# A change to a kernel

A Trainium2 kernel in raw Bass. Each change is traced through the code before it is run; then its result is given, and at the end why.

## The inputs

From the reference program:

~~~python
kernel_name = 'mk_dlrm_tower_d1_rec_r8_1a981c'
~~~

The reference program's inputs, by name, type and shape:

~~~text
dense_ctx: float32 [2048, 16]
ids: int32 [2048, 40]
tbl_0: float32 [125000, 32]
tbl_1: float32 [1000, 32]
tbl_2: float32 [12500, 32]
tbl_3: float32 [12500, 32]
tbl_4: float32 [1000, 32]
tbl_5: float32 [12500, 32]
tbl_6: float32 [12500, 32]
tbl_7: float32 [12500, 32]
tbl_8: float32 [1000, 32]
tbl_9: float32 [1250, 32]
tbl_10: float32 [12500, 32]
tbl_11: float32 [1250, 32]
tbl_12: float32 [1250, 32]
tbl_13: float32 [12500, 32]
tbl_14: float32 [1250, 32]
tbl_15: float32 [125000, 32]
tbl_16: float32 [125000, 32]
tbl_17: float32 [1000, 32]
tbl_18: float32 [1000, 32]
tbl_19: float32 [1000, 32]
tbl_20: float32 [12500, 32]
tbl_21: float32 [1250, 32]
tbl_22: float32 [125000, 32]
tbl_23: float32 [12500, 32]
tbl_24: float32 [1250, 32]
tbl_25: float32 [125000, 32]
tbl_26: float32 [125000, 32]
tbl_27: float32 [1000, 32]
tbl_28: float32 [12500, 32]
tbl_29: float32 [1000, 32]
tbl_30: float32 [1000, 32]
tbl_31: float32 [1000, 32]
tbl_32: float32 [1250, 32]
tbl_33: float32 [1250, 32]
tbl_34: float32 [1000, 32]
tbl_35: float32 [1250, 32]
tbl_36: float32 [1250, 32]
tbl_37: float32 [12500, 32]
tbl_38: float32 [1000, 32]
tbl_39: float32 [1250, 32]
W_top1: float32 [796, 512]
b_top1: float32 [512]
W_top2: float32 [512, 256]
b_top2: float32 [256]
W_top3: float32 [256, 1]
L0_rec_W: float32 [780, 32, 32]
~~~

## The kernel

This version passes the check below. Lines that stand in the diff are not repeated here, as marked.

~~~python
from contextlib import ExitStack
import numpy as np
import concourse.bass as bass
from concourse import mybir
P = 128
B = 2048
F = 40
D = 32
NS = 4
N = B // NS
NT = N // P
GS = P // D
NG = F // GS
OHG = 2
GG = NG - OHG
PV = 125
SLOT = 4
SPT = D // SLOT
STEPS = [(gs, gd) for gs in range(NG) for gd in range(gs + 1)]
ROW = [g * (g + 1) // 2 for g in range(NG + 1)]
PAIRED = [j for j, (gs, gd) in enumerate(STEPS) if gs != gd]
NQ = len(PAIRED)
KT = (len(STEPS) + SPT - 1) // SPT
# ... lines 24 to 29 stand in the diff
WR = 5
# ... lines 31 to 54 stand in the diff
          w_parts, out):
    kts = [vocab[g * GS] // PV for g in range(OHG)]
    KTM = max(kts)
    OHSTEPS = sum(kts)
    assert all(v == kts[i // GS] * PV for i, v in enumerate(vocab[:OHG * GS]))
    with ExitStack() as ctx:
        def sb(name, shape, dt):
            return ctx.enter_context(nc.sbuf_tensor(name, shape, dt))
        def sem(name):
            return ctx.enter_context(nc.semaphore(name))
        ring = ctx.enter_context(nc.psum_tensor("ring", [P, RING, 2, N], F32))
        zbank = ctx.enter_context(nc.psum_tensor("zbank", [P, N], F32))
# ... lines 67 to 75 stand in the diff
        con = sb("con", [P, consts.shape[1]], F32)
        enat = sb("enat", [P, GG, NT, P], F32)
        eT = sb("eT", [P, NG, N], F32)
        idx = sb("idx", [P, GG, NT, GS], I32)
        idraw = sb("idraw", [P, OHG * GS * B // P], I32)
        idhalf = sb("idhalf", [P, OHG * GS * B // P], F16)
        idb = sb("idb", [P, OHG, GS, N], F16)
# ... lines 83 to 89 stand in the diff
        yrow = sb("yrow", [1, N], F32)
        dense = sb("dense", [DENSE, N], F32)
        def stage(g):
            return h1[:].rearrange("p k n -> p (k n)")[0:PV, (g % 2) * GS * KTM * D:(g % 2 + 1) * GS * KTM * D]\
                .rearrange("p (f k d) -> p f k d", f=GS, d=D)
        def rest(g):
# ... lines 96 to 106 stand in the diff
        vcol = [con[:, c0 + g * KTM:c0 + (g + 1) * KTM] for g in range(OHG)]
        ident = con[:, c0 + OHG * KTM:c0 + OHG * KTM + P]
        b1c, b2c, w3c = vec[:, 0:4], vec[:, 4:6], vec[:, 6:8]
        idraw_in = sem("idraw_in")
        idhalf_ready = sem("idhalf_ready")
        idhalf_out = sem("idhalf_out")
        con_in = sem("con_in")
        vec_in = sem("vec_in")
        wraw_in = [sem(f"wraw_in{c}") for c in range(NWC)]
        w_hi = sem("w_hi")
        w_lo = sem("w_lo")
# ... lines 118 to 125 stand in the diff
        part_hi = sem("part_hi")
        part_rest = sem("part_rest")
        part_mid = sem("part_mid")
        part_lo = sem("part_lo")
        idb_in = [sem(f"idb_in{g}") for g in range(OHG)]
        idx_in = [sem(f"idx_in{g}") for g in range(GG)]
        gathered = [sem(f"gathered{g}") for g in range(GG)]
        dense_in = sem("dense_in")
        hot_ready = sem("hot_ready")
        hot_used = sem("hot_used")
# ... lines 136 to 147 stand in the diff
        block = ctx.enter_context(nc.Block())
# ... lines 149 to 217 stand in the diff
                                out=enat[:, g, t, f * D:(f + 1) * D], out_offset=None,
                                in_=tables[(OHG + g) * GS + f],
                                in_offset=bass.IndirectOffsetOnAxis(ap=idx[:, g, t, f:f + 1], axis=0),
                            ).then_inc(gathered[g], 16)
            gather_slice(0)
            with pool.Fori(1, NS) as s:
                gather_slice(s)
        @block.vector
        def _(dve):
            def split_tables(g):
                dve.wait_ge(part_hi, g + 1)
                if g:
                    dve.wait_ge(part_lo, g)
                nc.vector.tensor_tensor(rest(g), stage(g), tsplit[g][0:PV, 0], ALU.subtract).then_inc(part_rest, 1)
# ... lines 232 to 303 stand in the diff
                    nc.scalar.activation(h1[:, t], src, ACT.Relu, bias=b1c[:, t:t + 1]).then_inc(mlp_ev, 1)
                elif t < NM - 1:
                    m = t - H1 // P
                    nc.scalar.activation(h2[:, m], src, ACT.Relu, bias=b2c[:, m:m + 1]).then_inc(mlp_ev, 1)
                else:
                    nc.scalar.activation(yrow[:], src[0:1], ACT.Copy).then_inc(mlp_ev, 1)
# ... lines 310 to 347 stand in the diff
                if g >= 2:
                    act.wait_ge(part_rest, g - 1)
                for f in range(GS):
                    act.dma_start(stage(g)[:, f], tables[g * GS + f].rearrange("(p k) d -> p k d", k=kts[g]))\
                       .then_inc(table_in[g], 16)
                if g >= 1:
                    split_parts = [g - 1] if g < OHG - 1 else [g - 1, g]
                else:
                    split_parts = []
                for q in split_parts:
                    act.wait_ge(table_in[q], 16 * GS)
# ... lines 359 to 440 stand in the diff
                pick = sel[:, SELW - D - m * SLOT:SELW - m * SLOT]
                if m == 0 and (k or not is_first(s)):
                    pe.wait_ge(z_ev, s * KT + k)
                in_tile = range(k * SPT, j)
                last = z_tile_done(j) is not None
                if last and k == KT - 1:
# ... lines 447 to 453 stand in the diff
                u = UOFF[j]
                if gs != gd:
                    for h in range(2):
                        pe.wait_ge(multiplied, s * NU + u + h + 1)
                        for i in range(2):
                            a = 2 * h + i
                            fresh = m == 0 or (a >= 2 and all(STEPS[q][0] == STEPS[q][1] for q in in_tile))
                            mm = nc.tensor.matmul(zbank[a * D:(a + 1) * D], pick, prod[:, (u + h) % PR, i],
                                                  start=fresh, stop=last, skip_group_check=True)
                        mm.then_inc(reduced, 1)
                else:
                    pe.wait_ge(multiplied, s * NU + u + 1)
                    for i, rows in enumerate((P, 2 * D)):
                        mm = nc.tensor.matmul(zbank[i * D:(i + 1) * D], pick[0:rows], prod[0:rows, u % PR, i],
                                              start=(m == 0), stop=last, skip_group_check=True)
                    mm.then_inc(reduced, 1)
# ... lines 470 to 476 stand in the diff
                        pe.wait_ge(mlp_ev, s * NM + H1 // P)
                    m = t - H1 // P
                    w, x = w2s[:, k, m * P:(m + 1) * P], h1[:, k]
                else:
                    if k == 0:
                        pe.wait_ge(mlp_ev, s * NM + NM - 1)
                    w, x, dst = w3c[:, k:k + 1], h2[:, k], dst[0:1]
# ... lines 484 to 521 stand in the diff
                if t >= RING:
                    pe.wait_ge(mlp_ev, (NS - 1) * NM + t - RING + 1)
                for k in range(MLP_K[t]):
                    mlp(NS - 1, t, k, ring[:, t % RING, 0])
def field_order(vocab):
    small = sorted((f for f in range(F) if vocab[f] % PV == 0), key=lambda f: (vocab[f], f))[:OHG * GS]
    return small + [f for f in range(F) if f not in small]
def pair_index(i, j):
    return i * (2 * F - i - 1) // 2 + (j - i - 1)
def lay_out_pairs(W, order):
    def mat(src, dst):
        return W[pair_index(src, dst)] if src < dst else W[pair_index(dst, src)].T
    pairs = np.empty((GS, D, NQ, GS, D), W.dtype)
    own = np.empty((GS, D, NG, 2, D), W.dtype)
    for a in range(GS):
        for q, j in enumerate(PAIRED):
            gs, gd = STEPS[j]
            for b in range(GS):
                pairs[a, :, q, b] = mat(order[gs * GS + a], order[gd * GS + b])
# ... lines 541 to 547 stand in the diff
        k, m = j // SPT, j % SPT
        for a in range(GS):
            for q in range(GS):
                if gs != gd:
                    pair = (order[gs * GS + a], order[gd * GS + q])
                elif a == 0 or (a == 1 and q < 2):
                    pair = (order[gs * GS + (q + 1 + a) % GS], order[gs * GS + q])
                else:
                    continue
                rows[a * D + m * SLOT + q, k] = pair_index(min(pair), max(pair))
    for a in range(GS):
        for r in range(SLOT):
            rows[a * D + (SPT - 1) * SLOT + r, KT - 1] = F * (F - 1) // 2 + a * SLOT + r
    return rows
def constants(kts):
    KTM = max(kts)
    sel = np.zeros((P, SELW), np.float32)
    sel[np.arange(P), SELW - D + np.arange(P) // D] = 1
    dsel = np.zeros((P, GS * D), np.float32)
    for r in range(DENSE):
        dsel[r, (r // SLOT) * D + (SPT - 1) * SLOT + r % SLOT] = 1
    vcol = np.zeros((P, len(kts), KTM), np.float32)
    for g, k in enumerate(kts):
        vcol[:, g, :k] = np.arange(P)[:, None] * k + np.arange(k)
    return np.concatenate([sel, dsel, vcol.reshape(P, -1), np.eye(P, dtype=np.float32)], axis=1)
def kernel(dense_ctx, ids, W_top1, b_top1, W_top2, b_top2, W_top3, L0_rec_W, **tables):
    import numpy as _np
    import concourse.bacc as _bacc
    from concourse import mybir as _mybir
    from concourse.bass_utils import run_bass_kernel_spmd as _run
    tabs = [_np.asarray(tables[f"tbl_{f}"]) for f in range(F)]
    order = field_order([t.shape[0] for t in tabs])
    vocab = [tabs[f].shape[0] for f in order]
    kts = [vocab[g * GS] // PV for g in range(OHG)]
    idT = _np.asarray(ids).T[order]
    noh = OHG * GS
    w_pairs, w_own = lay_out_pairs(_np.asarray(L0_rec_W), order)
    arrays = {
        "ids_oh": idT[:noh].reshape(P, -1),
        "ids_g": idT[noh:].reshape(GG, GS, NS, NT, P).transpose(2, 4, 0, 3, 1),
        "ctxT": _np.asarray(dense_ctx).reshape(NS, N, DENSE).transpose(0, 2, 1),
        "w_pairs": w_pairs,
        "w_own": w_own,
        "w1": _np.asarray(W_top1)[top_rows(order)],
        "w2": _np.asarray(W_top2).reshape(H1 // P, P, H2).transpose(1, 0, 2),
        "vecs": _np.concatenate([_np.asarray(x).reshape(-1, P).T for x in (b_top1, b_top2, W_top3)], axis=1),
        "consts": constants(kts),
    }
    for i, f in enumerate(order):
        arrays[f"table{i}"] = tabs[f]
    arrays = {k: _np.ascontiguousarray(v) for k, v in arrays.items()}
    nc = _bacc.Bacc("TRN2", target_bir_lowering=False, num_devices=1)
# ... lines 600 to 606 stand in the diff
    r = _run(nc, [arrays], core_ids=[0])
    return r.results[0]["y"].reshape(B, 1)
~~~

## The check

Each version is built for the chip and then run in the instruction-level simulator with its race detector on. The run must end, and the outputs must be finite and agree with the reference within bounds. A version can fail by a data race, a semaphore race, a deadlock, NaN or inf, wrong values, a read of memory that it has not written, or a refusal by the build. The simulator fills memory that was never written with NaN and refuses most reads of bytes that still belong to an earlier tile.

## Change 1, to the kernel above

~~~diff
--- before.py
+++ after.py
@@ -24,6 +24,7 @@
 UNITS = [2 if gs != gd else 1 for gs, gd in STEPS]
 UOFF = [sum(UNITS[:j]) for j in range(len(STEPS) + 1)]
 NU = UOFF[-1]
+LAST = len(STEPS) - 1
 H1, H2 = 512, 256
 RING = 3
 PR = 4
@@ -31,24 +32,37 @@
 WC = 4
 NWC = (NQ + WC - 1) // WC
 STAGES = 3
-LEAD = 4
-OR = 6
+SR = 3
+ZC = 3
+OR = 4
 DENSE = 16
 SELW = D + (SPT - 1) * SLOT
 ALU = mybir.AluOpType
 ACT = mybir.ActivationFunctionType
 F32, F32R, BF16, F16, I32 = (mybir.dt.float32, mybir.dt.float32r, mybir.dt.bfloat16, mybir.dt.float16,
                              mybir.dt.int32)
-MLP_AT = [(6, 11), (11, 17), (17, 24), (24, 32), (32, 36), (36, 41), (42, 46)]
+EARLY = 3
+LOOKUP_AT = [(41, 46), (47, 51)]
+TAKE_AT = [46, 50]
+EARLY_TURN_AT = {2: 52}
+TURN_AT = {3: 1, 4: 4, 5: 9, 6: 15, 7: 22, 8: 30, 9: 38}
+MLP_AT = [(4, 9), (9, 15), (15, 22), (22, 30), (30, 34), (34, 38), (39, 41)]
 MLP_K = [KT] * (H1 // P) + [H1 // P] * (H2 // P) + [H2 // P]
 NM = len(MLP_K)
+ZCOPY_AT = 33
 def mlp_at(j):
     return [(t, k) for t, (a, b) in enumerate(MLP_AT) for k in range(MLP_K[t])
             if a + k * (b - a) // MLP_K[t] == j]
-def turn_at(j):
-    return next((g for g in range(OHG, NG) if turn_step(g) == j), None)
-def turn_step(g):
-    return max(ROW[g] - LEAD, 0)
+def lookups_at(j, kts):
+    return [(g, k) for g, (a, b) in enumerate(LOOKUP_AT) for k in range(kts[g]) if a + k * (b - a) // kts[g] == j]
+def group_at(table, j):
+    return next((g for g, step in table.items() if step == j), None)
+def ring_slot(u):
+    return 1 if u == NU - 1 else u % RING
+def unit_before(u):
+    return next(v for v in range(u - 1, -NU, -1) if ring_slot(v % NU) == ring_slot(u))
+def row_before(g):
+    return (0, g - SR) if g > SR else (1, g - SR + NG - 1)
 def z_tile_done(j):
     return j // SPT if j % SPT == SPT - 1 or j == len(STEPS) - 1 else None
 def build(nc, vocab, ids_oh, ids_g, ctxT, w_pairs, w_own, w1, w2, vecs, consts, tables, scratch,
@@ -67,9 +81,9 @@
         misc = ctx.enter_context(nc.psum_tensor("misc", [P, N], F32))
         wst = sb("wst", [P, WR, GS, P], F32R)
         wown = sb("wown", [P, NG, 2, D], F32)
-        stack = sb("stack", [P, 2, GS, N], F32R)
+        stack = sb("stack", [P, SR, GS, N], F32R)
         ehi = sb("ehi", [P, N], F32R)
-        elo = sb("elo", [P, N], F32R)
+        elo = sb("elo", [P, 2, N], F32R)
         w1s = sb("w1s", [P, KT, H1], F32)
         w2s = sb("w2s", [P, H1 // P, H2], F32)
         vec = sb("vec", [P, 8], F32)
@@ -83,7 +97,7 @@
         hot = sb("hot", [P, OR, GS, N], BF16)
         tsplit = [sb(f"tsplit{g}", [P, 3, GS, kts[g], D], BF16) for g in range(OHG)]
         prod = sb("prod", [P, PR, 2, N], F32)
-        zcur = sb("zcur", [P, KT, N], F32)
+        zcur = sb("zcur", [P, ZC, N], F32)
         zprev = sb("zprev", [P, KT, N], F32)
         h1 = sb("h1", [P, H1 // P, N], F32)
         h2 = sb("h2", [P, H2 // P, N], F32)
@@ -96,11 +110,11 @@
             return h2[:].rearrange("p k n -> p (k n)")[0:PV, 0:GS * KTM * D].rearrange("p (f k d) -> p f k d", f=GS, d=D)
         def w_raw(c):
             i = c % (2 * PR)
-            return prod[:, i // 2, i % 2, 0:P * w_steps(c)]
+            return prod[0:w_rows(c), i // 2, i % 2]
         def w_part(c, part):
-            return zprev[:, part * STAGES + c % STAGES, 0:P * w_steps(c)]
-        def w_steps(c):
-            return min(WC, NQ - c * WC)
+            return zprev[0:w_rows(c), part * STAGES + c % STAGES]
+        def w_rows(c):
+            return min(WC, NQ - c * WC) * D
         sel = con[:, 0:SELW]
         dsel = con[0:DENSE, SELW:SELW + GS * D]
         c0 = SELW + GS * D
@@ -118,8 +132,9 @@
         w_out = [sem(f"w_out{c}") for c in range(NWC)]
         w_in = [sem(f"w_in{i}") for i in range(WR)]
         wown_in = sem("wown_in")
-        stack_in = [sem("stack_in_even"), sem("stack_in_odd")]
         elo_ready = sem("elo_ready")
+        lo_in = sem("lo_in")
+        stack_in = [sem(f"stack_in{i}") for i in range(SR)]
         w1_in = sem("w1_in")
         w2_in = sem("w2_in")
         table_in = [sem(f"table_in{g}") for g in range(OHG)]
@@ -136,12 +151,13 @@
         turned = sem("turned")
         mlp_ready = sem("mlp_ready")
         et_ready = sem("et_ready")
+        taken = sem("taken")
         mlp_ev = sem("mlp_ev")
         u_ready = sem("u_ready")
         multiplied = sem("multiplied")
         reduced = sem("reduced")
         z_ev = sem("z_ev")
-        zprev_ready = sem("zprev_ready")
+        z_moved = sem("z_moved")
         y_stored = sem("y_stored")
         pool_passed = sem("pool_passed")
         pe_passed = sem("pe_passed")
@@ -149,69 +165,81 @@
         def is_first(s):
             return isinstance(s, int) and s == 0
         def stacks(s, g):
-            each = 16 * 4 * GS
-            return s * (each * len(range(2 - g % 2, NG, 2))) + each * ((g - 1) // 2 + 1)
+            return 32 * (s * ((NG - 1) // SR) + (g - 1) // SR + 1)
         def wait_apart(eng, s, value, passed):
             eng.wait_ge(s, value)
             eng.sem_inc(passed, 1)
         @block.sync
         def _(sp):
-            sp.dma_start(idraw[:], ids_oh).then_inc(idraw_in, 16)
-            sp.dma_start(con[:], consts).then_inc(con_in, 16)
             def load_raw(c):
-                sp.dma_start(w_raw(c), w_pairs[:, c * WC * P:c * WC * P + w_steps(c) * P]).then_inc(wraw_in[c], 16)
-            for c in range(min(2 * PR, NWC)):
-                load_raw(c)
-            sp.wait_ge(idhalf_ready, 1)
-            sp.dma_start(scratch.rearrange("(p n) -> p n", p=P), idhalf[:]).then_inc(idhalf_out, 16)
-            sp.wait_ge(idhalf_out, 16)
+                sp.dma_start(w_raw(c), w_pairs[c * WC * D:c * WC * D + w_rows(c)]).then_inc(wraw_in[c], 16)
             def load_ids_broadcast(s):
                 for g in range(OHG):
                     src = scratch.rearrange("(g f s n) -> s g f n", g=OHG, f=GS, s=NS)[s, g]
                     sp.dma_start(idb[:, g], src.partition_broadcast(P)).then_inc(idb_in[g], 16)
-            def build_stacks(s, load_next):
-                for g in range(1, NG):
-                    sp.wait_ge(elo_ready, s * (NG - 1) + g)
-                    for f in range(GS):
-                        for i, part in enumerate((ehi, ehi, elo, elo)):
-                            sp.dma_start(stack[i * D:(i + 1) * D, g % 2, f].bitcast(F32),
-                                         part[f * D:(f + 1) * D].bitcast(F32)).then_inc(stack_in[g % 2], 16)
-                    if load_next and g >= OHG:
-                        load_indices(s, g)
-                if load_next:
+            def load_indices(s, g):
+                sp.wait_ge(gathered[g - OHG], s * (16 * NT * GS))
+                sp.dma_start(idx[:, g - OHG], ids_g[s, :, g - OHG]).then_inc(idx_in[g - OHG], 16)
+            def build_stack(s, g):
+                slot = g % SR
+                sp.wait_ge(taken, s * NG + g + 1)
+                sp.dma_start(stack[D:2 * D, slot].bitcast(F32), stack[0:D, slot].bitcast(F32)).then_inc(stack_in[slot], 16)
+                sp.wait_ge(elo_ready, s * (NG - 1) + g)
+                for f in range(GS):
+                    sp.dma_start(stack[2 * D:3 * D, slot, f].bitcast(F32),
+                                 elo[f * D:(f + 1) * D, g % 2].bitcast(F32)).then_inc(lo_in, 16)
+                sp.wait_ge(lo_in, 16 * GS * (s * (NG - 1) + g))
+                sp.dma_start(stack[3 * D:4 * D, slot].bitcast(F32), stack[2 * D:3 * D, slot].bitcast(F32)).then_inc(stack_in[slot], 16)
+            def slice_loads(s, last=False):
+                if not last:
                     sp.wait_ge(hot_ready, s * OHSTEPS + OHSTEPS)
                     load_ids_broadcast(s + 1)
-                    sp.wait_ge(reduced, s * NU + NU)
-                    sp.dma_start(dense[:], ctxT[s + 1]).then_inc(dense_in, 16)
-            def load_indices(s, g):
-                sp.wait_ge(gathered[g - OHG], s * (16 * NT * GS) + 16 * NT * GS)
-                sp.dma_start(idx[:, g - OHG], ids_g[s + 1, :, g - OHG]).then_inc(idx_in[g - OHG], 16)
+                    load_indices(s + 1, OHG)
+                if not is_first(s):
+                    sp.wait_ge(reduced, s * NU)
+                    sp.dma_start(dense[:], ctxT[s]).then_inc(dense_in, 16)
+                for g in range(EARLY, NG):
+                    build_stack(s, g)
+                    if not last:
+                        load_indices(s + 1, g)
+                if not last:
+                    for g in range(1, EARLY):
+                        build_stack(s + 1, g)
+            sp.dma_start(idraw[:], ids_oh).then_inc(idraw_in, 16)
+            sp.dma_start(con[:], consts).then_inc(con_in, 16)
+            load_raw(0)
+            sp.wait_ge(idhalf_ready, 1)
+            sp.dma_start(scratch.rearrange("(p n) -> p n", p=P), idhalf[:]).then_inc(idhalf_out, 16)
+            for c in range(1, min(2 * PR, NWC)):
+                load_raw(c)
+            sp.wait_ge(idhalf_out, 16)
             load_ids_broadcast(0)
             sp.dma_start(wown[:], w_own).then_inc(wown_in, 16)
+            sp.dma_start(dense[:], ctxT[0]).then_inc(dense_in, 16)
             for c in range(NWC):
+                if c == STAGES:
+                    build_stack(0, 1)
                 sp.wait_ge(w_lo, c + 1)
                 for part in range(2):
-                    for a in range(GS):
-                        sp.dma_start(w_parts[c * WC:c * WC + w_steps(c), part * D:(part + 1) * D, a].rearrange("q e n -> e q n"),
-                                     w_part(c, part)[a * D:(a + 1) * D].rearrange("e (q n) -> e q n", n=P)).then_inc(w_out[c], 16)
+                    n = w_rows(c) // D
+                    sp.dma_start(w_parts[c * WC:c * WC + n, part], w_part(c, part)).then_inc(w_out[c], 16)
                 if c + 2 * PR < NWC:
                     load_raw(c + 2 * PR)
-            sp.dma_start(dense[:], ctxT[0]).then_inc(dense_in, 16)
+            build_stack(0, 2)
             sp.dma_start(w1s[:], w1).then_inc(w1_in, 16)
             sp.dma_start(w2s[:], w2).then_inc(w2_in, 16)
             sp.dma_start(vec[:], vecs).then_inc(vec_in, 16)
-            build_stacks(0, True)
+            slice_loads(0)
             with sp.Fori(1, NS - 1) as s:
-                build_stacks(s, True)
-            build_stacks(NS - 1, False)
+                slice_loads(s)
+            slice_loads(NS - 1, last=True)
         @block.gpsimd
         def _(pool):
-            passed = pool_passed
             def gather_slice(s):
                 for g in range(GG):
                     pool.wait_ge(idx_in[g], s * 16 + 16)
                     if not is_first(s):
-                        wait_apart(pool, turned, (s - 1) * GG + g + 1, passed)
+                        wait_apart(pool, turned, (s - 1) * GG + g + 1, pool_passed)
                     for f in range(GS):
                         for t in range(NT):
                             pool.indirect_dma_start(
@@ -232,72 +260,100 @@
                 dve.wait_ge(part_mid, g + 1)
                 nc.vector.tensor_tensor(tsplit[g][0:PV, 2], rest(g), tsplit[g][0:PV, 1],
                                         ALU.subtract).then_inc(part_lo, 1)
-            def build_hot(s):
-                n = 0
-                for g in range(OHG):
+            def build_hot(s, g, k):
+                n = sum(kts[:g]) + k
+                if k == 0:
                     dve.wait_ge(idb_in[g], s * 16 + 16)
-                    for k in range(kts[g]):
-                        if n >= OR:
-                            dve.wait_ge(hot_used, s * OHSTEPS + (n - OR + 1))
-                        elif n == 0 and not is_first(s):
-                            dve.wait_ge(hot_used, s * OHSTEPS)
-                        nc.vector.tensor_scalar(hot[0:PV, n % OR], idb[0:PV, g], vcol[g][0:PV, k:k + 1],
-                                                None, ALU.is_equal).then_inc(hot_ready, 1)
-                        n += 1
+                if n >= OR:
+                    dve.wait_ge(hot_used, s * OHSTEPS + (n - OR + 1))
+                elif n == 0 and not is_first(s):
+                    dve.wait_ge(hot_used, s * OHSTEPS)
+                nc.vector.tensor_scalar(hot[0:PV, n % OR], idb[0:PV, g], vcol[g][0:PV, k:k + 1],
+                                        None, ALU.is_equal).then_inc(hot_ready, 1)
             def split_w(c):
                 dve.wait_ge(w_hi, c + 1)
                 if c >= STAGES:
-                    dve.wait_ge(w_out[c - STAGES], 16 * 2 * GS)
+                    dve.wait_ge(w_out[c - STAGES], 16 * 2)
                 nc.vector.tensor_tensor(w_part(c, 1).bitcast(F32R), w_raw(c), w_part(c, 0),
                                         ALU.subtract).then_inc(w_lo, 1)
             def low_parts(s, g):
                 dve.wait_ge(et_ready, s * NG + g + 1)
-                nc.vector.tensor_tensor(elo[:], eT[:, g], ehi[:].bitcast(F32),
+                if g > 2:
+                    dve.wait_ge(lo_in, 16 * GS * (s * (NG - 1) + g - 2))
+                elif not is_first(s):
+                    dve.wait_ge(lo_in, 16 * GS * (s * (NG - 1) + 1 - g))
+                nc.vector.tensor_tensor(elo[:, g % 2], eT[:, g], ehi[:].bitcast(F32),
                                         ALU.subtract).then_inc(elo_ready, 1)
-            def multiply(s):
-                u = 0
-                for g in range(1, OHG):
-                    low_parts(s, g)
+            def multiply(s, last=False):
                 for j, (gs, gd) in enumerate(STEPS):
-                    if turn_at(j - 1) is not None:
-                        low_parts(s, turn_at(j - 1))
-                    for h in range(UNITS[j]):
+                    g = group_at(TURN_AT, j - 1)
+                    if g is not None:
+                        low_parts(s, g)
+                    if not last:
+                        g = group_at(EARLY_TURN_AT, j - 1)
+                        if g is not None:
+                            low_parts(s + 1, g)
+                        if j - 1 in TAKE_AT[1:]:
+                            low_parts(s + 1, TAKE_AT.index(j - 1))
+                        for g, k in lookups_at(j + 1, kts):
+                            build_hot(s + 1, g, k)
+                    for u in range(UOFF[j], UOFF[j + 1]):
                         dve.wait_ge(u_ready, s * NU + u + 1)
-                        if u >= PR:
+                        if u >= PR or not is_first(s):
                             dve.wait_ge(reduced, s * NU + (u - PR + 1))
-                        elif u == 0 and not is_first(s):
-                            dve.wait_ge(reduced, s * NU)
                         e_d = eT[:, gd:gd + 1, :].to_broadcast([P, 2, N])
-                        nc.vector.tensor_tensor(prod[:, u % PR], ring[:, u % RING], e_d,
+                        nc.vector.tensor_tensor(prod[:, u % PR], ring[:, ring_slot(u)], e_d,
                                                 ALU.mult).then_inc(multiplied, 1)
-                        u += 1
             dve.wait_ge(idraw_in, 16)
             nc.vector.tensor_copy(idhalf[:], idraw[:]).then_inc(idhalf_ready, 1)
             for g in range(OHG):
                 split_tables(g)
-            for c in range(NWC):
+            for c in range(STAGES):
                 split_w(c)
             dve.wait_ge(con_in, 16)
-            build_hot(0)
+            for g in range(OHG):
+                for k in range(kts[g]):
+                    build_hot(0, g, k)
+            low_parts(0, 1)
+            for c in range(STAGES, NWC):
+                split_w(c)
+            dve.wait_ge(w_lo, NWC)
+            low_parts(0, 2)
             multiply(0)
-            with dve.Fori(1, NS) as s:
-                build_hot(s)
+            with dve.Fori(1, NS - 1) as s:
                 multiply(s)
+            multiply(NS - 1, last=True)
         @block.scalar
         def _(act):
             def take_group(s, g):
+                if not is_first(s):
+                    act.wait_ge(multiplied, (s - 1) * NU + UOFF[ROW[NG - 1] + g + 1])
                 if g:
-                    if g >= 2:
-                        act.wait_ge(stack_in[(g - 1) % 2], stacks(s, g - 1))
-                    elif not is_first(s):
-                        act.wait_ge(stack_in[(NG - 1) % 2], stacks(s - 1, NG - 1))
+                    if g > 1 or not is_first(s):
+                        act.wait_ge(elo_ready, s * (NG - 1) + g - 1)
                     nc.scalar.activation(ehi[:], misc[:], ACT.Copy)
-                nc.scalar.activation(eT[:, g], misc[:], ACT.Copy).then_inc(et_ready, 1)
+                cp = nc.scalar.activation(eT[:, g], misc[:], ACT.Copy)
+                cp.then_inc(et_ready, 1)
+                if g:
+                    back, row = row_before(g)
+                    if not (back and is_first(s)):
+                        act.wait_ge(u_ready, (s - back) * NU + UOFF[ROW[row + 1] - 1])
+                    for f in range(GS):
+                        cp = nc.scalar.activation(stack[0:D, g % SR, f], misc[f * D:(f + 1) * D], ACT.Copy)
+                    cp.then_inc(taken, 1)
+                else:
+                    act.wait_ge(et_ready, s * NG + 1)
+                    act.sem_inc(taken, 1)
             def load_w(s, q):
                 if is_first(s):
-                    act.wait_ge(w_out[q // WC], 16 * 2 * GS)
-                for i in range(2):
-                    act.dma_start(wst[2 * D * i:2 * D * (i + 1), q % WR].bitcast(F32), w_parts[q]).then_inc(w_in[q % WR], 16)
+                    act.wait_ge(w_out[q // WC], 16 * 2)
+                act.dma_start(wst[:, q % WR].bitcast(F32), w_parts[q].partition_broadcast(2)).then_inc(w_in[q % WR], 16)
+            def take_z(s, k):
+                if k == ZC and is_first(s):
+                    for c in range(NWC - STAGES, NWC):
+                        act.wait_ge(w_out[c], 16 * 2)
+                dst = zcur[:, k] if k < ZC else zprev[:, k]
+                nc.scalar.activation(dst, zbank[:], ACT.Copy).then_inc(z_ev, 1)
             def take_mlp(t, done, src):
                 act.wait_ge(mlp_ready, done + t + 1)
                 if t < H1 // P:
@@ -310,38 +366,41 @@
             def store_y(s):
                 act.wait_ge(mlp_ev, s * NM + NM)
                 act.dma_start(out[s], yrow[:]).then_inc(y_stored, 16)
-            def slice_copies(s):
+            def slice_copies(s, last=False):
                 if not is_first(s):
-                    act.wait_ge(u_ready, s * NU)
-                for q in range(WR):
-                    load_w(s, q)
-                n = 0
-                for g in range(OHG):
-                    n += kts[g]
-                    act.wait_ge(hot_used, s * OHSTEPS + n)
-                    take_group(s, g)
-                for j in range(len(STEPS) + 1):
-                    g = turn_at(j)
+                    act.wait_ge(reduced, s * NU)
+                    take_z(s - 1, KT - 1)
+                for j in range(len(STEPS)):
+                    g = group_at(TURN_AT, j)
                     if g is not None:
                         act.wait_ge(turned, s * GG + (g - OHG + 1))
                         take_group(s, g)
-                    if j in PAIRED[:NQ - WR]:
-                        act.wait_ge(u_ready, s * NU + UOFF[j + 1])
-                        load_w(s, PAIRED.index(j) + WR)
+                    g = group_at(EARLY_TURN_AT, j)
+                    if g is not None and not last:
+                        act.wait_ge(turned, (s + 1) * GG + (g - OHG + 1))
+                        take_group(s + 1, g)
+                    if j in PAIRED:
+                        q = PAIRED.index(j) + WR
+                        if q < NQ or not last:
+                            act.wait_ge(u_ready, s * NU + UOFF[j + 1])
+                            load_w(s + q // NQ, q % NQ)
                     k = z_tile_done(j - 1) if j else None
                     if k is not None:
                         act.wait_ge(reduced, s * NU + UOFF[j])
-                        nc.scalar.activation(zcur[:, k], zbank[:], ACT.Copy).then_inc(z_ev, 1)
+                        take_z(s, k)
                     if not is_first(s):
                         for t, k in mlp_at(j):
                             if k == MLP_K[t] - 1:
                                 take_mlp(t, (s - 1) * NM, misc[:])
                                 if t == NM - 1:
                                     store_y(s - 1)
-                if not is_first(s):
-                    act.wait_ge(y_stored, s * 16)
-                act.wait_ge(z_ev, s * KT + KT)
-                nc.scalar.activation(zprev[:], zcur[:], ACT.Copy).then_inc(zprev_ready, 1)
+                    if j == ZCOPY_AT:
+                        act.wait_ge(z_ev, s * KT + ZC)
+                        nc.scalar.activation(zprev[:, 0:ZC], zcur[:], ACT.Copy).then_inc(z_moved, 1)
+                    if j in TAKE_AT and not last:
+                        g = TAKE_AT.index(j)
+                        act.wait_ge(hot_used, (s + 1) * OHSTEPS + sum(kts[:g + 1]))
+                        take_group(s + 1, g)
             for g in range(GG):
                 act.dma_start(idx[:, g], ids_g[0, :, g]).then_inc(idx_in[g], 16)
             for g in range(OHG):
@@ -359,82 +418,84 @@
                     nc.scalar.activation(tsplit[q][0:PV, 0], stage(q), ACT.Copy).then_inc(part_hi, 1)
                     act.wait_ge(part_rest, q + 1)
                     nc.scalar.activation(tsplit[q][0:PV, 1], rest(q), ACT.Copy).then_inc(part_mid, 1)
-            for c in range(NWC):
+            def split_w(c):
                 act.wait_ge(wraw_in[c], 16)
                 if c >= STAGES:
-                    act.wait_ge(w_out[c - STAGES], 16 * 2 * GS)
+                    act.wait_ge(w_out[c - STAGES], 16 * 2)
                 nc.scalar.activation(w_part(c, 0).bitcast(F32R), w_raw(c), ACT.Copy).then_inc(w_hi, 1)
+            for c in range(STAGES):
+                split_w(c)
+            for g in range(OHG):
+                act.wait_ge(hot_used, sum(kts[:g + 1]))
+                take_group(0, g)
+            for c in range(STAGES, NWC):
+                split_w(c)
+            for q in range(WR):
+                load_w(0, q)
+            act.wait_ge(turned, 1)
+            take_group(0, 2)
+            slice_copies(0)
             act.wait_ge(vec_in, 16)
-            slice_copies(0)
-            with act.Fori(1, NS) as s:
+            with act.Fori(1, NS - 1) as s:
                 slice_copies(s)
+            slice_copies(NS - 1, last=True)
+            act.wait_ge(reduced, NS * NU)
+            take_z(NS - 1, KT - 1)
             for t in range(NM):
                 take_mlp(t, (NS - 1) * NM, ring[:, t % RING, 0])
             store_y(NS - 1)
             act.wait_ge(y_stored, NS * 16)
         @block.tensor
         def _(pe):
-            passed = pe_passed
-            def look_up(s):
-                n = 0
-                for g in range(OHG):
-                    if g or not is_first(s):
-                        pe.wait_ge(et_ready, s * NG + g)
-                    if is_first(s):
-                        pe.wait_ge(part_lo, g + 1)
-                    for k in range(kts[g]):
-                        pe.wait_ge(hot_ready, s * OHSTEPS + n + 1)
-                        for part in range(3):
-                            for f in range(GS):
-                                mm = nc.tensor.matmul(misc[f * D:(f + 1) * D], tsplit[g][0:PV, part, f, k],
-                                                      hot[0:PV, n % OR, f], start=(k == 0 and part == 0),
-                                                      stop=(k == kts[g] - 1 and part == 2))
-                        mm.then_inc(hot_used, 1)
-                        n += 1
+            def look_up(s, g, k):
+                n = sum(kts[:g]) + k
+                if k == 0 and is_first(s):
+                    pe.wait_ge(part_lo, g + 1)
+                pe.wait_ge(hot_ready, s * OHSTEPS + n + 1)
+                for part in range(3):
+                    for f in range(GS):
+                        mm = nc.tensor.matmul(misc[f * D:(f + 1) * D], tsplit[g][0:PV, part, f, k],
+                                              hot[0:PV, n % OR, f], start=(k == 0 and part == 0),
+                                              stop=(k == kts[g] - 1 and part == 2))
+                mm.then_inc(hot_used, 1)
             def turn(s, g):
                 pe.wait_ge(gathered[g - OHG], s * (16 * NT * GS) + 16 * NT * GS)
-                pe.wait_ge(et_ready, s * NG + g)
-                tiles = len([t for t in range(NM) if MLP_AT[t][1] <= turn_step(g)])
-                if tiles and not is_first(s):
-                    pe.wait_ge(mlp_ev, (s - 1) * NM + tiles)
                 for t in range(NT):
                     mm = nc.tensor.transpose(misc[:, t * P:(t + 1) * P], enat[:, g - OHG, t], ident)
                 mm.then_inc(turned, 1)
-            def unit_is_free(s, u, apart=False):
-                if u < RING and (u or is_first(s)):
-                    return
-                count = s * NU + (u - RING + 1 if u else 0)
-                if apart and not is_first(s):
-                    wait_apart(pe, multiplied, count, passed)
-                else:
-                    pe.wait_ge(multiplied, count)
-            def make_u(s, j):
+            def make_unit(s, u):
+                j = next(i for i in range(len(STEPS)) if UOFF[i + 1] > u)
                 gs, gd = STEPS[j]
-                u = UOFF[j]
+                h = u - UOFF[j]
+                if gs != gd and h == 0:
+                    q = PAIRED.index(j)
+                    if gd == 0:
+                        pe.wait_ge(stack_in[gs % SR], stacks(s, gs))
+                    pe.wait_ge(w_in[q % WR], (s * (NQ // WR) + q // WR + 1) * 16)
+                if gs == gd == 0:
+                    pe.wait_ge(et_ready, s * NG + 1)
+                    if is_first(s):
+                        pe.wait_ge(wown_in, 16)
+                v = unit_before(u)
+                if v >= 0 or not is_first(s):
+                    if gs == gd and not isinstance(s, int):
+                        wait_apart(pe, multiplied, s * NU + v + 1, pe_passed)
+                    else:
+                        pe.wait_ge(multiplied, s * NU + v + 1)
+                dst = ring[:, ring_slot(u)]
                 if gs != gd:
                     q = PAIRED.index(j)
-                    if gd == 0:
-                        pe.wait_ge(stack_in[gs % 2], stacks(s, gs))
-                    pe.wait_ge(w_in[q % WR], (s * (NQ // WR) + q // WR + 1) * 32)
-                    for h in range(2):
-                        unit_is_free(s, u + h)
-                        for i in range(2):
-                            mm = nc.tensor.matmul(ring[:, (u + h) % RING, i], wst[:, q % WR, 2 * h + i],
-                                                  stack[:, gs % 2, 2 * h + i], start=True, stop=True)
-                        mm.then_inc(u_ready, 1)
-                else:
-                    if gs == 0:
-                        pe.wait_ge(et_ready, s * NG + 1)
-                        if is_first(s):
-                            pe.wait_ge(wown_in, 16)
-                    unit_is_free(s, u, apart=True)
+                    for i in range(2):
+                        mm = nc.tensor.matmul(dst[:, i], wst[:, q % WR, 2 * h + i],
+                                              stack[:, gs % SR, 2 * h + i], start=True, stop=True)
+                else:
                     for i in range(2):
                         for q in range(GS):
                             r = (q + 1 + i) % GS
                             rows = slice(r * D, (r + 1) * D)
-                            mm = nc.tensor.matmul(ring[q * D:(q + 1) * D, u % RING, i], wown[rows, gs, i],
+                            mm = nc.tensor.matmul(dst[q * D:(q + 1) * D, i], wown[rows, gs, i],
                                                   eT[rows, gs], start=True, stop=True)
-                    mm.then_inc(u_ready, 1)
+                mm.then_inc(u_ready, 1)
             def reduce(s, j):
                 gs, gd = STEPS[j]
                 k, m = j // SPT, j % SPT
@@ -447,7 +508,7 @@
                     if is_first(s):
                         pe.wait_ge(dense_in, 16)
                     else:
-                        wait_apart(pe, dense_in, s * 16 + 16, passed)
+                        wait_apart(pe, dense_in, s * 16 + 16, pe_passed)
                     for a in range(GS):
                         nc.tensor.matmul(zbank[a * D:(a + 1) * D], dsel[:, a * D:(a + 1) * D], dense[:],
                                          start=False, stop=(gs == gd and a >= 2), skip_group_check=True)
@@ -470,7 +531,8 @@
             def mlp(s, t, k, dst):
                 if t < H1 // P:
                     if t == 0 and k == 0:
-                        pe.wait_ge(zprev_ready, s + 1)
+                        pe.wait_ge(z_moved, s + 1)
+                        pe.wait_ge(z_ev, s * KT + KT)
                     w, x = w1s[:, k, t * P:(t + 1) * P], zprev[:, k]
                 elif t < NM - 1:
                     if k == 0:
@@ -484,38 +546,60 @@
                 mm = nc.tensor.matmul(dst, w, x, start=(k == 0), stop=(k == MLP_K[t] - 1))
                 if k == MLP_K[t] - 1:
                     mm.then_inc(mlp_ready, 1)
-            def slice_steps(s):
-                look_up(s)
-                make_u(s, 0)
-                held_by_group = True
-                groups = OHG
+            def slice_steps(s, last=False):
+                misc_free = (taken, s * NG + EARLY)
                 for j in range(len(STEPS)):
-                    g = turn_at(j)
+                    g = group_at(TURN_AT, j)
                     if g is not None:
+                        pe.wait_ge(*misc_free)
                         turn(s, g)
-                        held_by_group, groups = True, g + 1
-                    if j + 1 < len(STEPS):
-                        make_u(s, j + 1)
+                        misc_free = (taken, s * NG + g + 1)
+                    g = group_at(EARLY_TURN_AT, j)
+                    if g is not None and not last:
+                        pe.wait_ge(*misc_free)
+                        turn(s + 1, g)
+                        misc_free = (taken, (s + 1) * NG + g + 1)
+                    if j < LAST:
+                        make_unit(s, UOFF[j + 1])
+                    elif not last:
+                        make_unit(s + 1, 0)
                     if j:
                         reduce(s, j - 1)
+                    elif not is_first(s):
+                        reduce(s - 1, LAST)
+                    if j < LAST and UNITS[j + 1] == 2:
+                        make_unit(s, UOFF[j + 1] + 1)
                     if not is_first(s):
                         for t, k in mlp_at(j):
-                            if k == 0 and held_by_group:
-                                pe.wait_ge(et_ready, s * NG + groups)
-                            elif k == 0:
-                                pe.wait_ge(mlp_ev, (s - 1) * NM + t)
-                            held_by_group = False
+                            if k == 0:
+                                pe.wait_ge(*misc_free)
+                                misc_free = (mlp_ev, (s - 1) * NM + t + 1)
                             mlp(s - 1, t, k, misc[:])
-                reduce(s, len(STEPS) - 1)
-                if not is_first(s):
-                    pe.wait_ge(mlp_ev, s * NM)
+                    if not last:
+                        for g, k in lookups_at(j, kts):
+                            if k == 0:
+                                pe.wait_ge(*misc_free)
+                                misc_free = (taken, (s + 1) * NG + g + 1)
+                            look_up(s + 1, g, k)
             pe.wait_ge(con_in, 16)
+            for g in range(EARLY):
+                if g:
+                    pe.wait_ge(taken, g)
+                if g < OHG:
+                    for k in range(kts[g]):
+                        look_up(0, g, k)
+                else:
+                    turn(0, g)
+                if g == 0:
+                    make_unit(0, 0)
             slice_steps(0)
             pe.wait_ge(w1_in, 16)
             pe.wait_ge(w2_in, 16)
             pe.wait_ge(vec_in, 16)
-            with pe.Fori(1, NS) as s:
+            with pe.Fori(1, NS - 1) as s:
                 slice_steps(s)
+            slice_steps(NS - 1, last=True)
+            reduce(NS - 1, LAST)
             for t in range(NM):
                 if t == 0:
                     pe.wait_ge(multiplied, NS * NU)
@@ -541,7 +625,7 @@
         for g in range(NG):
             for i in range(2):
                 own[a, :, g, i] = mat(order[g * GS + a], order[g * GS + (a - 1 - i) % GS])
-    return pairs.reshape(P, NQ * P), own.reshape(P, NG, 2, D)
+    return pairs.transpose(2, 1, 0, 3, 4).reshape(NQ * D, GS * P), own.reshape(P, NG, 2, D)
 def top_rows(order):
     rows = np.zeros((P, KT), np.int64)
     for j, (gs, gd) in enumerate(STEPS):
@@ -600,7 +684,7 @@
     ap = {k: nc.dram_tensor(k, v.shape, _mybir.dt.from_np(v.dtype), kind="ExternalInput").ap()
           for k, v in arrays.items()}
     scratch = nc.dram_tensor("scratch", (noh * B,), F16, kind="Internal").ap()
-    w_parts = nc.dram_tensor("w_parts", (NQ, 2 * D, GS, P), F32, kind="Internal").ap()
+    w_parts = nc.dram_tensor("w_parts", (NQ, 2, D, GS * P), F32, kind="Internal").ap()
     out = nc.dram_tensor("y", (NS, 1, N), F32, kind="ExternalOutput").ap()
     build(nc, vocab, ap["ids_oh"], ap["ids_g"], ap["ctxT"], ap["w_pairs"], ap["w_own"], ap["w1"], ap["w2"], ap["vecs"],
           ap["consts"], [ap[f"table{i}"] for i in range(F)], scratch, w_parts, out)
~~~

### Trace

1. The hunks, in order.
 - Constants: LAST=54, SR=3, ZC=3, OR 6→4. New schedule tables, `ring_slot`, `unit_before`, `row_before`.
 - Buffers: `stack` has 3 slots, `elo` 2 and `zcur` 3. `w_raw`/`w_part` become row blocks of `prod`/`zprev`.
 - Semaphores: `lo_in`, `taken` and `z_moved` are new, and `stack_in` is one per slot.
 - Sync: new stack building, index prefetch, and `dense` loads.
 - Vector: lookups, low parts and prod waits are spread over the steps.
 - Scalar: `take_group` also writes `stack[0:D]`, `take_z` is new, and the end block of `slice_copies` is gone.
 - Tensor: units are made singly, and slice s+1 overlaps the tail of slice s.
 - Host: `w_pairs` and `w_parts` are laid out anew.

2. Ring. NU = 45·2+10 = 100. `ring_slot(99)` = 1.
 - `unit_before(0)` gives -4 (unit 96, slot 0), `unit_before(1)` gives -1 (unit 99), `unit_before(2)` gives -2 (98), and `unit_before(99)` gives 97.
 - Each predecessor has the same slot, and `multiplied >= s*NU + v + 1` counts exactly it.
 - Could the PE stall before `reduce(s, j-1)`? Unit UOFF[j+1] needs a multiply that itself needs reductions at least six units back, and step j-2 is already reduced. It moves on.
 - At a slice boundary, `make_unit(s+1, 0)` needs 97 multiplies, and the own unit's product is reduced at j=0 of the next slice.

3. `prod`. The wait `reduced >= s*NU + (u - PR + 1)` for u=0 asks s·100-3. Since 100%4=0, slot u%4 last held unit u-4 across the boundary too. Unit 3 needs s·100, supplied by `reduce(s - 1, LAST)` at j=0, before the units of step 2 are multiplied.

4. Stack slots. `row_before` gives g=1→(1,7), 2→(1,8), 3→(1,9), 4→(0,1), all equal mod 3. The wait ends at UOFF[ROW[row+1]-1], past the row's last paired unit.
 - `stacks` counts two DMAs, 32 per build and three builds per slot per slice.
 - Can the copy into `stack[D:2D]` still read `stack[0:D]` when ACT overwrites that? The PE waited for that `stack_in`, and ACT waits `u_ready` after it.
 - Sync waits `taken` before the first copy and `lo_in` before the last.

5. `elo`. For g>2 the wait is 64·(9s+g-2); for g=1 it is 64·9s, and for g=2 64·(9s-1). Those name the same-parity predecessors 9 and 8 of the old slice. Sync waits each total before the next group's DMAs, so no later increment can meet a threshold early. `ehi` is guarded by `elo_ready`.

6. `misc`, slice s≥1. Turns are at 1, 4, 9, 15, 22, 30, 38. MLP tiles finish at 8, 14, 21, 28, 33, 37, 40. Lookups run 41..45 and 47..50, and the early turn is at 52. `misc_free` passes the right count each time. For group 0, `sem_inc(taken)` follows a wait on `et_ready`, so the read has finished.

7. Hot ring of four: does it deadlock? At step j the vector engine builds for PE step j+1, before its own multiplies.
 - PE lookups of step j follow a unit that can need step j's first multiply. So it suffices that n-4 lies at step j-1 or before, hence at most four lookups in two adjacent steps.
 - `rest` needs 128·KTM ≤ 1024 elements of `h2`, so KTM ≤ 8.
 - Eight over four steps gives 2,2,2,2; eight over five gives 2,2,1,2,1. Both fit.

8. `zprev`. It holds the weight staging in columns 0..5 at the start. `take_z(0, 3)` waits `w_out[9..11]`, and the older ones are chained through `split_w`. In later slices the first write inside the step loop is at j=32, while the MLP's last read of `zprev` is at j=28. ACT passed `mlp_ready` for that tile first. `z_moved` and `z_ev` together cover all seven columns for the PE.

9. Weights. One DMA per load adds 16, and the count (9s + q//5 + 1)·16 matches. The row order hi, lo, hi, lo against the stack's hi, hi, lo, lo is kept by `partition_broadcast(2)`. The access-pattern ranks differ across some DMAs, but element counts agree (128·512); no printed rule refuses this. The host transpose puts rows at (q,e) and columns at (a,b,d), consistent with `wst`.

10. `dense` and `idx`. `dense` is reloaded after `reduced >= s*NU`, which is after its matmuls. `idx` is reloaded after `gathered` reaches the preceding slice's full count. `eT` is rewritten after `multiplied` through step 45+g. In each case a wait stands between reader and writer.

11. The removed end block held four things: `act.wait_ge(y_stored, s * 16)`, a `z_ev` wait, the full copy, and `zprev_ready`. The last three are replaced (step 8). Who waits on `y_stored` now?
 - `store_y` waits `mlp_ev`, then issues `act.dma_start(out[s], yrow[:]).then_inc(y_stored, 16)`.
 - The only wait left is `act.wait_ge(y_stored, NS * 16)` after the last slice.
 - `yrow` is `[1, N]`, a single buffer. `take_mlp` writes it with only a `mlp_ready` wait.

12. Trips. Slice 1, j=40: `yrow` written for slice 0, DMA issued. Slice 2, j=40: `yrow` written for slice 1, with no wait on the first DMA. The same holds in slice 3 and in the tail. `mlp_ev` orders only the ACT write before the DMA, not the DMA's read before the next write.

13. Does another chain close it? Later `load_w` DMAs go on the same ACT queue and reach ACT through `w_in` and `u_ready`. The Trainium skill's DMA page says completion is not FIFO per issuing engine. It grants that, within one queue of one SDMA engine, a later completion implies earlier reads are finished. `load_w`'s source has an outer dimension of 2, so by that page's rule it uses at most two engines. Whether it covers those that read `yrow` is not shown here. Many steps lie between, so the values would probably be right, but time is not an order.

14. Weighing. Counts, slots and deadlock conditions close everywhere else. The one open access is the reuse of `yrow` while the preceding store has no waiter, so the forecast is a data race, met first in slice 2. The doubt is whether the detector treats later DMAs on the ACT queue as ordering the earlier read.

Verdict before the run: it fails with a data race (chance of passing: 37 in 100).

### Result

The version passed the check.

## Why change 1 passed

A near version deadlocked:

~~~text
DeadlockException: Deadlock detected!
simulate(): machine quiescent with 13 timeline(s) still parked — deadlock:
  Core 0: PE waits for ACT, ACT waits for SP, SP waits for DVE, DVE waits for PE.
  The program has branches, so an instruction said to be still to come may never run.
  Core 0: PE is stuck at I-3808 (EventSemaphore, just before kernel.py:488): et_ready (Sem173) is 0 and must be >= 1. ACT I-2842 (Activation, kernel.py:331) would add 1, but comes 22 instructions after I-2806, where ACT is stuck; 29 more instructions would add to it.
[cut]
~~~

From that version to this one (the hunks that bear on the fault; one other is left out):

~~~diff
--- before.py
+++ after.py
@@ -218,4 +218,6 @@
             sp.dma_start(dense[:], ctxT[0]).then_inc(dense_in, 16)
             for c in range(NWC):
+                if c == STAGES:
+                    build_stack(0, 1)
                 sp.wait_ge(w_lo, c + 1)
                 for part in range(2):
@@ -224,6 +226,5 @@
                 if c + 2 * PR < NWC:
                     load_raw(c + 2 * PR)
-            for g in range(1, EARLY):
-                build_stack(0, g)
+            build_stack(0, 2)
             sp.dma_start(w1s[:], w1).then_inc(w1_in, 16)
             sp.dma_start(w2s[:], w2).then_inc(w2_in, 16)
@@ -308,12 +309,15 @@
             for g in range(OHG):
                 split_tables(g)
+            for c in range(STAGES):
+                split_w(c)
             dve.wait_ge(con_in, 16)
             for g in range(OHG):
                 for k in range(kts[g]):
                     build_hot(0, g, k)
-            for c in range(NWC):
+            low_parts(0, 1)
+            for c in range(STAGES, NWC):
                 split_w(c)
-            for g in range(1, EARLY):
-                low_parts(0, g)
+            dve.wait_ge(w_lo, NWC)
+            low_parts(0, 2)
             multiply(0)
             with dve.Fori(1, NS - 1) as s:
@@ -414,17 +419,20 @@
                     act.wait_ge(part_rest, q + 1)
                     nc.scalar.activation(tsplit[q][0:PV, 1], rest(q), ACT.Copy).then_inc(part_mid, 1)
-            for c in range(NWC):
+            def split_w(c):
                 act.wait_ge(wraw_in[c], 16)
                 if c >= STAGES:
                     act.wait_ge(w_out[c - STAGES], 16 * 2)
                 nc.scalar.activation(w_part(c, 0).bitcast(F32R), w_raw(c), ACT.Copy).then_inc(w_hi, 1)
+            for c in range(STAGES):
+                split_w(c)
+            for g in range(OHG):
+                act.wait_ge(hot_used, sum(kts[:g + 1]))
+                take_group(0, g)
+            for c in range(STAGES, NWC):
+                split_w(c)
             for q in range(WR):
                 load_w(0, q)
-            for g in range(EARLY):
-                if g < OHG:
-                    act.wait_ge(hot_used, sum(kts[:g + 1]))
-                else:
-                    act.wait_ge(turned, g - OHG + 1)
-                take_group(0, g)
+            act.wait_ge(turned, 1)
+            take_group(0, 2)
             slice_copies(0)
             act.wait_ge(vec_in, 16)
~~~

The prologue could most easily have broken. `OR` is 4, so `build_hot(0, g, k)` soon waits on `hot_used`. PE runs `make_unit(0, 0)` between the two lookup groups, and that waits for `et_ready` 1 from `take_group(0, 0)`.

In the near version ACT reached that copy only after every `split_w`. From c=3 a split waits on `w_out[c - STAGES]`; SP sends that after `w_lo`; DVE split only after all of `build_hot`, which waited for PE. The message prints this ring: PE, ACT, SP, DVE, PE, with `et_ready` at 0. The exact waits of ACT, SP and DVE are likely `w_out[0]`, `w_lo` 1 and `hot_used`; the printed part of the message does not name them.

Here both engines run `for c in range(STAGES)` first. ACT's first three splits need no `w_out`, so `take_group(0, g)` follows with only `hot_used` ahead. SP gets `w_lo` 1 to 3, then `build_stack(0, 1)`, whose `taken` 2 and `elo_ready` 1 come from `take_group(0, 1)` and `low_parts(0, 1)`, both before split 3. `build_stack(0, 2)` follows all twelve chunks. The deciding rule, that each wait needs an increment not queued behind itself, follows from the code and the message.

The trace in hindsight. Step 14 forecast a race that the check did not report. Steps 11 and 12 read the code rightly: it is true that no `y_stored` wait remains before `yrow` is rewritten, and the earlier kernel had `act.wait_ge(y_stored, s * 16)`. Step 13 saw the later `load_w` DMAs on ACT's queue, whose `w_in` leads through PE back to ACT, yet step 14 took a report as the likelier result. The detector reported nothing. Likely it credits that chain; no message says so. The DMA page promises no completion order per issuing engine, but it grants the read order of step 13 within one queue of one SDMA engine; which engines the `yrow` store uses was not shown.

No step walked the start-up across the four engines. Step 7 tested the four-slot hot ring only inside the steady slices, and step 8 used `w_out` only for the reuse of `zprev`, without following `w_hi`, `w_lo`, `w_out` and `et_ready` through the start-up, so step 14's claim that the deadlock conditions close everywhere else had not been shown. The order of `split_w(c)`, `build_hot(0, g, k)` and `take_group(0, g)` was printed, so that deadlock check could have been closed. The ring, stack and MLP counts in steps 2, 4 and 6 recount correctly.

To carry over. When a change shortens a ring and reorders a prologue over several engines, walk each engine's first waits together until every one has its increment. A removed DMA wait needs its remaining queue order weighed separately for the detector and for the chip.
